# A change to a kernel

A Trainium2 kernel in raw Bass. Each change is traced through the code before it is run; then its result is given, and at the end why.

## The inputs

The reference program's inputs, by name, type and shape:

~~~text
L0_attn_X: float32 [4, 1024, 128]
L0_attn_Wq: float32 [128, 1024]
L0_attn_Wk: float32 [128, 1024]
L0_attn_Wv: float32 [128, 1024]
L0_attn_Wpost: float32 [1024, 128]
L0_ffn_router_w: float32 [8, 128]
L0_ffn_w1: float32 [8, 128, 256]
L0_ffn_w2: float32 [8, 256, 128]
L0_c: float32 [4, 128]
L0_wmod: float32 [128, 768]
L1_attn_Wq: float32 [128, 128]
L1_attn_Wk: float32 [128, 128]
L1_attn_Wv: float32 [128, 128]
L1_attn_Wo: float32 [128, 128]
L1_ffn_gate_w: float32 [8, 128]
L1_ffn_w1: float32 [8, 128, 128]
L1_ffn_b1: float32 [8, 128]
L1_ffn_w2: float32 [8, 128, 128]
L1_ffn_b2: float32 [8, 128]
L1_ffn_w3: float32 [8, 128, 128]
L1_ffn_b3: float32 [8, 128]
L1_ffn_sw1: float32 [256, 128]
L1_ffn_sw2: float32 [256, 128]
L1_ffn_sw3: float32 [128, 256]
L1_c: float32 [4, 128]
L1_wmod: float32 [128, 768]
L2_attn_wq: float32 [128, 32]
L2_attn_bq: float32 [32]
L2_attn_wqc: float32 [32, 0]
L2_attn_bqc: float32 [0]
L2_attn_wqr: float32 [128, 128]
L2_attn_bqr: float32 [128]
L2_attn_wkv: float32 [128, 32]
L2_attn_bkv: float32 [32]
L2_attn_wkr: float32 [128, 128]
L2_attn_bkr: float32 [128]
L2_attn_wkc: float32 [32, 0]
L2_attn_bkc: float32 [0]
L2_attn_wv: float32 [32, 128]
L2_attn_bv: float32 [128]
L2_attn_wo: float32 [128, 128]
L2_attn_bo: float32 [128]
L2_ffn_ln_gamma: float32 [128]
L2_ffn_ln_beta: float32 [128]
L2_ffn_abel_w: float32 [128, 128]
L2_ffn_abel_b: float32 [128]
L2_ffn_moe_gate_w: float32 [128, 8]
L2_ffn_moe_gate_b: float32 [8]
L2_ffn_ew1: float32 [8, 128, 256]
L2_ffn_eb1: float32 [8, 256]
L2_ffn_ew2: float32 [8, 256, 128]
L2_ffn_eb2: float32 [8, 128]
L2_ffn_gens: float32 [3, 128, 128]
L2_ffn_gc_w: float32 [256, 1]
L2_ffn_gc_b: float32 [1]
L2_c: float32 [4, 128]
L2_wmod: float32 [128, 768]
L3_attn_Wq_w: float32 [128, 128]
L3_attn_Wq_b: float32 [128]
L3_attn_Wk_w: float32 [128, 128]
L3_attn_Wk_b: float32 [128]
L3_attn_Wv_w: float32 [128, 128]
L3_attn_Wv_b: float32 [128]
L3_attn_Wo_w: float32 [128, 128]
L3_attn_Wo_b: float32 [128]
L3_attn_Ww_w: float32 [16, 128]
L3_attn_Ww_b: float32 [16]
L3_attn_Wr_w: float32 [16, 128]
L3_attn_Wr_b: float32 [16]
L3_ffn_gate_w: float32 [8, 128]
L3_ffn_gate_b: float32 [8]
L3_ffn_w1: float32 [8, 512, 128]
L3_ffn_b1: float32 [8, 512]
L3_ffn_w2: float32 [8, 128, 512]
L3_ffn_b2: float32 [8, 128]
L3_c: float32 [4, 128]
L3_wmod: float32 [128, 768]
~~~

## The kernel

This version passes the check below. Parts that the changes do not touch are left out, as marked.

~~~python
from contextlib import ExitStack
import concourse.bass as bass
from concourse import mybir
F32 = mybir.dt.float32
F32R = mybir.dt.float32r
BF16 = mybir.dt.bfloat16
I32 = mybir.dt.int32
U32 = mybir.dt.uint32
ALU = mybir.AluOpType
ACT = mybir.ActivationFunctionType
AX = mybir.AxisListType.X
P = 128
BATCH = 4
SEQ = 1024
# ... lines 15 to 18 left out
CH = 512
# ... lines 20 to 27 left out
def load_and_modulation(nc, t, sem, d):
# ... lines 29 to 33 left out
    with ExitStack() as ctx:
# ... lines 35 to 42 left out
        with nc.Block() as block:
            @block.sync
            def _(sp):
# ... lines 46 to 51 left out
                sp.dma_start(t.ident[:], d["ident"]).then_inc(s_once, 16)
# ... lines 53 to 80 left out
def norm_transpose(nc, t, sem, name, layer, shift, scale, load=None):
    add = not t.first
# ... lines 83 to 92 left out
    STEPS = 6
# ... lines 94 to 219 left out
def route(nc, t, sem, name, src, router, bias, kind):
# ... lines 221 to 226 left out
    shape = [P, NT, EXPERTS]
    with ExitStack() as ctx:
        def sb(n, s, dt=F32):
            return ctx.enter_context(nc.sbuf_tensor(f"{name}_{n}", s, dt))
        lg, rest = sb("lg", shape), sb("rest", shape)
# ... lines 232 to 238 left out
        with nc.Block() as block:
# ... lines 240 to 263 left out
            def _(dve):
# ... lines 265 to 282 left out
                last = None
                for i in range(NT):
                    last = dve.max(top[:, i], lg[:, i])
# ... lines 286 to 290 left out
                for i in range(NT):
                    last = dve.max_index(where[:, i], top[:, i], lg[:, i])
# ... lines 293 to 318 left out
def experts(nc, t, sem, name, src, acc, hid, w1_d, w2_d, b1_d, b2_d, act_fn, gate_at):
    parts = hid // (2 * P)
# ... lines 321 to 332 left out
    with ExitStack() as ctx:
        def sb(n, s, dt=F32):
            return ctx.enter_context(nc.sbuf_tensor(f"{name}_{n}", s, dt))
# ... lines 336 to 346 left out
        with nc.Block() as block:
            @block.sync
            def _(sp):
# ... lines 350 to 357 left out
                with sp.Fori(0, EXPERTS // 2 - 1) as i:
                    for k in range(2):
                        sp.wait_ge(s_y, (2 * i + k + 1) * NCH * parts + 2)
# ... lines 361 to 364 left out
            def _(pe):
                def up(i, u, part):
# ... lines 367 to 369 left out
                    pe.wait_ge(s_h, i * units * parts + n + 1)
# ... lines 371 to 380 left out
                def down(i, u, part):
                    k, n = u // NCH, u * parts + part
                    pe.wait_ge(s_h, i * units * parts + n + 3)
# ... lines 384 to 400 left out
            def _(act):
                act.sem_inc(s_g, 2)
                with act.Fori(0, EXPERTS // 2) as i:
                    for u in range(units):
                        k = u // NCH
                        for part in range(parts):
                            n = u * parts + part
                            act.wait_ge(s_up, i * units * parts + n + 1)
                            if act_fn is None:
                                act.wait_ge(s_h, i * units * parts + n + 1)
                                act.activation(relu[:, n % 2], up_ps[n % 2], ACT.Relu).then_inc(s_relu, 1)
                            else:
                                act.wait_ge(s_y, i * units * parts + n + 1)
# ... lines 414 to 423 left out
            def _(dve):
# ... lines 425 to 427 left out
                def square(i, u, part):
                    n = u * parts + part
                    dve.wait_ge(s_relu, i * units * parts + n + 1)
                    dve.wait_ge(s_y, i * units * parts + n + 1)
                    dve.scalar_tensor_tensor(h[:, n % 2], up_ps[n % 2], 0.0, relu[:, n % 2], ALU.max,
                                             ALU.mult).then_inc(s_h, 1)
                def weigh(i, u):
                    dve.wait_ge(s_y, i * units * parts + (u + 1) * parts + 2)
# ... lines 436 to 469 left out
def open_gates(nc, t, sem, name, d, ctx, router, bias=None, norm=None):
# ... lines 471 to 476 left out
    with nc.sbuf_tensor(f"{name}_sel_f32", [P, 2 * EXPERTS, P], F32) as sel:
        def load(sp):
# ... lines 479 to 481 left out
            if bias is not None:
                sp.dma_start(bias_sb[:], bias.broadcast_to((P, EXPERTS))).then_inc(s, 16)
        if norm is not None:
            norm(load)
        with nc.Block() as block:
# ... lines 487 to 495 left out
            def _(dve):
                dve.wait_ge(s, 48 if bias is None else 64)
                dve.tensor_copy(t.ident_bf[:], t.ident[:]).then_inc(s_k, 1)
# ... lines 499 to 529 left out
        def sb(n, s, dt=F32):
            return ctx.enter_context(nc.sbuf_tensor(f"{name}_{n}", s, dt))
# ... lines 532 to 648 left out
        def sb(n, s, dt=F32):
            return ctx.enter_context(nc.sbuf_tensor(f"{name}_{n}", s, dt))
# ... lines 651 to 716 left out
def matrix_exponentials(nc, t, sem, d):
    s_in, s_v, s_mm = sem("expm_loaded"), sem("expm_vector_steps"), sem("expm_products")
    s_sq = sem("expm_squarings")
    FIRST = 22
    shape = [P, 2 * ROTATIONS, P]
    with ExitStack() as ctx:
        def sb(n, s, dt=F32):
            return ctx.enter_context(nc.sbuf_tensor(f"expm_{n}", s, dt))
# ... lines 725 to 732 left out
        ps = t.PS[:, 0:2, :].rearrange("p b f -> p (b f)")[:, 0:2 * ROTATIONS * P].rearrange("p (m f) -> p m f", f=P)
        with nc.Block() as block:
            @block.sync
            def _(sp):
                sp.dma_start(b1[:], d["L2_gens"]).then_inc(s_in, 16)
                sp.dma_start(table[:], d["expm_table"]).then_inc(s_in, 16)
            @block.tensor
            def _(pe):
                def products(left, right):
                    for m in range(ROTATIONS):
                        pe.matmul(ps[:, 2 * m, :], left[:, 2 * m + 1, :], right[:, 2 * m, :], start=True, stop=True)
                        last = pe.matmul(ps[:, 2 * m + 1, :], left[:, 2 * m, :], right[:, 2 * m + 1, :],
                                         start=True, stop=True)
                    last.then_inc(s_mm, 1)
                pe.wait_ge(s_v, 2)
                for m in range(ROTATIONS):
                    last = pe.matmul(ps[:, m, :], ones[:], a[:, 2 * m, :], start=True, stop=True)
                last.then_inc(s_mm, 1)
# ... lines 751 to 766 left out
            def _(dve):
# ... lines 768 to 773 left out
                dve.wait_ge(s_in, 32)
# ... lines 775 to 780 left out
                done(dve.tensor_tensor(cand[:], cand[:], table[:, 1:2, :].broadcast_to(cand.shape), ALU.mult))
                done(dve.tensor_reduce(inv[:], cand[:], AX, ALU.max))
# ... lines 783 to 788 left out
                for j in range(3):
                    done(dve.tensor_scalar(diag[:, j], t.ident[:], TAYLOR[3 * j], None, ALU.mult))
                def bracket(j, out):
                    done(dve.scalar_tensor_tensor(out[:], b1[:], TAYLOR[3 * j + 1],
                                                  diag[:, j:j + 1].broadcast_to(shape), ALU.mult, ALU.add))
# ... lines 794 to 820 left out
def norm_features(nc, t, sem, xn, d):
    s_in, s_one = sem("n2_loaded"), sem("n2_ones_ready")
    s_mean, s_c, s_sq = sem("n2_means"), sem("n2_centred"), sem("n2_squares")
    s_var, s_v, s_sd, s_xn = sem("n2_variances"), sem("n2_vector_steps"), sem("n2_deviation"), sem("n2_normalised")
    with ExitStack() as ctx:
        def sb(n, s, dt=F32):
            return ctx.enter_context(nc.sbuf_tensor(f"n2_{n}", s, dt))
# ... lines 828 to 831 left out
        with nc.Block() as block:
            @block.sync
            def _(sp):
                sp.dma_start(affine[:], d["L2_norm"]).then_inc(s_in, 16)
# ... lines 836 to 865 left out
            def _(dve):
# ... lines 867 to 877 left out
                dve.wait_ge(s_in, 16)
# ... lines 879 to 896 left out
def mix(nc, t, sem, xn, d):
    s_in, s_w = sem("m2_loaded"), sem("m2_mix_weights_ready")
    s_p, s_a, s_m = sem("m2_products"), sem("m2_abel_ready"), sem("m2_moe_ready")
    s_z, s_g, s_v = sem("m2_mix_logits"), sem("m2_mix_gates"), sem("m2_vector_steps")
    with ExitStack() as ctx:
        def sb(n, s, dt=F32):
            return ctx.enter_context(nc.sbuf_tensor(f"m2_{n}", s, dt))
# ... lines 904 to 906 left out
        with nc.Block() as block:
            @block.sync
            def _(sp):
                sp.dma_start(wa[:], d["L2_abel_w"]).then_inc(s_in, 16)
                sp.dma_start(ba[:], d["L2_abel_b"]).then_inc(s_in, 16)
                sp.dma_start(mw[:], d["L2_mix_w"]).then_inc(s_in, 16)
                sp.dma_start(mb[:], d["L2_mix_b"].broadcast_to((P, 1))).then_inc(s_in, 16)
            @block.tensor
            def _(pe):
# ... lines 916 to 922 left out
                pe.wait_ge(s_in, 64)
# ... lines 924 to 935 left out
            def _(act):
# ... lines 937 to 941 left out
                act.wait_ge(s_in, 64)
# ... lines 943 to 951 left out
            def _(dve):
                dve.wait_ge(s_in, 64)
# ... lines 954 to 987 left out
HEADS = 16
HD = P // HEADS
def attention3(nc, t, sem, d):
    Q, K, V, W, R = 0, P, 2 * P, 3 * P, 3 * P + HEADS
    COLS = 3 * P + 2 * HEADS
    s_in, s_p, s_qkv = sem("a3_loaded"), sem("a3_projected"), sem("a3_biased")
# ... lines 994 to 996 left out
    with ExitStack() as ctx:
        def sb(n, s, dt=F32):
            return ctx.enter_context(nc.sbuf_tensor(f"a3_{n}", s, dt))
# ... lines 1000 to 1008 left out
        def load(sp):
            sp.dma_start(w[:], d["L3_qkvwr"]).then_inc(s_in, 16)
            sp.dma_start(bias[:], d["L3_qkvwr_b"].broadcast_to((P, COLS))).then_inc(s_in, 16)
            sp.dma_start(wo[:], d["L3_wo"]).then_inc(s_in, 16)
            sp.dma_start(bo[:], d["L3_bo"]).then_inc(s_in, 16)
        norm_transpose(nc, t, sem, "a3", 3, SHIFT_A, SCALE_A, load)
        with nc.Block() as block:
            @block.tensor
            def _(pe):
                pe.wait_ge(s_in, 64)
# ... lines 1019 to 1023 left out
                for s in range(BATCH):
                    pe.wait_ge(s_o, s + 1)
                    for half in range(2):
# ... lines 1027 to 1029 left out
                        for i in range(4):
                            j = 4 * half + i
                            mm = pe.transpose(t.PS[:, 4 + half, i * P:(i + 1) * P],
                                              o[:, s % 2, j * P:(j + 1) * P], t.ident[:])
# ... lines 1034 to 1050 left out
            def _(dve):
# ... lines 1052 to 1057 left out
                def by_head(ap):
                    return ap.rearrange("p i (h e) -> p i h e", e=HD)
                dve.wait_ge(s_in, 64)
# ... lines 1061 to 1068 left out
                for half, buf in ((0, prod), (1, sv)):
# ... lines 1070 to 1072 left out
                    last = dve.tensor_reduce(n2[:, tl], by_head(sq), AX, ALU.add)
                done(last)
# ... lines 1075 to 1081 left out
                done(dve.tensor_tensor(by_head(qkv[:, :, Q:V]), by_head(qkv[:, :, Q:V]),
                                       rec[:].unsqueeze(3).broadcast_to((P, NT, 2 * HEADS, HD)), ALU.mult))
                done(dve.tensor_tensor(by_head(qkv[:, :, V:W]), by_head(qkv[:, :, V:W]),
                                       qkv[:, :, W:R].unsqueeze(3).broadcast_to((P, NT, HEADS, HD)), ALU.mult))
                def finish(s):
# ... lines 1087 to 1090 left out
                    done(dve.tensor_reduce(out, sv[:].rearrange("p s f -> p f s"), AX, ALU.add))
                    tl = slice(s * TILES, (s + 1) * TILES)
                    out4 = out.rearrange("p (i h e) -> p i h e", h=HEADS, e=HD)
                    dve.tensor_tensor(out4, out4, qkv[:, tl, R:COLS].unsqueeze(3).broadcast_to((P, TILES, HEADS, HD)),
# ... lines 1095 to 1099 left out
                for s in range(BATCH):
                    q = qkv[:, s * TILES:(s + 1) * TILES, Q:K]
                    for s2 in range(BATCH):
                        last = dve.tensor_tensor(prod[:, s2].rearrange("p (i f) -> p i f", f=P), q,
                                                 qkv[:, s2 * TILES:(s2 + 1) * TILES, K:V], ALU.mult)
                    done(last)
                    if s:
                        dve.wait_ge(s_sv, s)
                    dve.tensor_reduce(score[:], prod[:].rearrange("p s (h e) -> p (s h) e", e=HD), AX,
# ... lines 1109 to 1121 left out
            def _(pool):
                FIRST, EACH = 9, 3
                for s in range(BATCH):
                    pool.wait_ge(s_s, s + 3)
                    pool.wait_ge(s_v, FIRST + 2 + EACH * s)
                    pool.tensor_tensor(sv[:].rearrange("p s (h e) -> p (s h) e", e=HD),
                                       qkv[:, :, V:W].rearrange("p i (h e) -> p i h e", e=HD),
                                       bcast(score[:], HD), ALU.mult).then_inc(s_sv, 1)
def causal_attention(nc, t, sem, name, layer, w_d, rows, rope_d, bias_d, down_d, scale):
    J, GROUPS = 4, HEADS // 4
    ITS = BATCH * GROUPS
    STEPS = 12
    LAG, RING, STACKS = 2, 4, 3
    ROWS, K9 = 64, HD + 1
    WIDTH = [512, 384, 256, 128, 512, 512, 512, 512, 512, 384, 256, 128]
    biased = bias_d is not None
    def keys_of(s):
        return (0, s) if s < 4 else (1, s - 4)
# ... lines 1140 to 1146 stand in the diff
        return WIDTH[s] > CH // 2 and s not in (0, 4)
    events = []
    def prologue(b, k):
        if k < 4:
            events.append(("R", b, k // 2, k % 2))
        elif k == 4:
            if biased:
# ... lines 1154 to 1160 left out
    for it in range(-1, ITS):
        for s in range(STEPS):
            x = it * STEPS + s - LAG
            for p in range(2):
                events.append(("Q", it, s, p))
                if x >= 0 and (p == 0 or halved(x % STEPS)):
                    events.append(("W", x, p))
            if s in (3, STEPS - 1) and it + 1 < ITS:
                events.append(("M", it + 1, int(s > 3)))
            if x >= 0:
                if x % STEPS in (3, STEPS - 1):
                    events.append(("A", 2 * (x // STEPS) + int(x % STEPS == STEPS - 1)))
            if x >= 1 and (x - 1) % STEPS in (3, STEPS - 1):
                events.append(("H", 2 * ((x - 1) // STEPS) + int((x - 1) % STEPS == STEPS - 1)))
# ... lines 1175 to 1180 left out
            b, g = divmod(it, GROUPS)
# ... lines 1182 to 1187 left out
    for x in (ITS * STEPS - 2, ITS * STEPS - 1):
        events.extend([("W", x, p) for p in range(2) if p == 0 or halved(x % STEPS)])
# ... lines 1190 to 1192 left out
    at_s, at_t = {}, {}
    ns = nt = 0
    for e in events:
        if e[0] == "Q":
            if e[1] + 1 < ITS:
                at_s["S", e[1] + 1, e[2], e[3]] = ns
# ... lines 1199 to 1203 left out
        elif e[0] in ("R", "H", "Y"):
            at_s[e] = ns
            ns += 1
        elif e[0] in ("D", "V", "N", "O"):
            at_t[e] = nt
            nt += 1
# ... lines 1210 to 1215 stand in the diff
    s_ld = [sem(f"{name}_stacks_loaded_{k}") for k in range(STACKS)]
    s_mr = [sem(f"{name}_maxima_placed_{c}") for c in range(2)]
    s_sp = sem(f"{name}_parts_written")
    s_ro, s_ge = sem(f"{name}_rotated"), sem(f"{name}_gelu")
    s_hi, s_lo = sem(f"{name}_high_parts"), sem(f"{name}_low_parts")
    s_rx, s_rc = sem(f"{name}_rotary_products"), sem(f"{name}_sums_inverted")
# ... lines 1222 to 1239 stand in the diff
        pair_ps = [t.PS[:, 2 * k:2 * k + 2, :] for k in range(2)]
        bank_ps = [t.PS[:, 4 + k, :] for k in range(3)]
        at_ps = t.PS[:, 7, :]
# ... lines 1243 to 1249 stand in the diff
                sp.dma_start(bd[:], bias_d[1]).then_inc(s_in, 16)
        LOADED = 16 * (6 if biased else 3)
        norm_transpose(nc, t, sem, name, layer, SHIFT_A, SCALE_A, load)
        with nc.Block() as block:
            @block.sync
            def _(sp):
                sp.wait_ge(s_ones, 2)
                for e in events:
                    if e[0] == "L":
                        it = e[1]
# ... lines 1260 to 1277 stand in the diff
                                         qs[row + 2:row + 4, it % STACKS].bitcast(F32)).then_inc(s_ld[it % STACKS], 16)
                    elif e[0] == "N":
                        _, it, c = e
                        k = 2 * it + c
                        sp.wait_ge(s_tf, at_t[e] + 1)
                        for h in range(2):
                            for p in range(2):
                                row = ROWS * h + 4 * HD
                                sp.dma_start(qs[row:row + 2, it % STACKS, p, c * CH:(c + 1) * CH].bitcast(F32)
# ... lines 1287 to 1289 left out
            def _(pool):
                pool.memset(ks[:].bitcast(F32), 1.0).then_inc(s_ones, 1)
                pool.memset(qs[:].bitcast(F32), 0.0).then_inc(s_ones, 1)
                pool.memset(vst[:], 1.0).then_inc(s_cst, 1)
                for e in events:
                    if e[0] == "R":
                        _, b, c, r = e
                        k = 4 * b + 2 * c + r
                        pool.wait_ge(s_sf, at_s[e] + 1)
# ... lines 1299 to 1302 left out
                    elif e[0] == "G":
                        b = e[1]
                        for c in range(2):
                            for r in range(2):
                                part = slice(c * CH, (c + 1) * CH)
                                pool.wait_ge(s_hi, 4 * b + 2 * c + r + 1)
                                pool.tensor_tensor(low[:, r, part], rot[:, r, part], high[:, r, part].bitcast(F32),
                                                   ALU.subtract).then_inc(s_lo, 1)
                    elif e[0] == "M":
# ... lines 1312 to 1324 stand in the diff
                                           ALU.subtract).then_inc(s_mx, 1)
                    elif e[0] == "Q" and e[1] >= 0 and e[3] == 1 and masked(e[2]):
                        _, it, s, _ = e
                        pool.wait_ge(s_tf, at_t["T", it, s, 3] + 1)
                        part = probs[:, (it * STEPS + s) % RING, :, 0:P]
                        pool.affine_select(part, part, [[0, J], [1, P]], ALU.is_ge, 0.0, base=0,
                                           channel_multiplier=-1).then_inc(s_mk, 1)
            @block.tensor
            def _(pe):
                def pair(e):
                    n = at_s[e]
                    if n >= 2:
                        pe.wait_ge(s_sf, n - 1)
                    return pair_ps[n % 2]
                def bank(e):
                    m = at_t[e]
                    if m >= 3:
                        pe.wait_ge(s_tf, m - 2)
                    return bank_ps[m % 3]
                def quad(it, s, p):
# ... lines 1345 to 1360 stand in the diff
                        if s in (0, 4) and p == 0:
                            pe.wait_ge(s_mr[c], 64 * (it + 1))
                        for h in range(2):
                            tp = bank(("T", it, s, 2 * p + h))
                            r = ROWS * h
                            pe.matmul(tp[:, 0:WIDTH[s]], ks[r:r + ROWS, it % STACKS, p, kt * P:(kt + 1) * P],
                                      qs[r:r + ROWS, it % STACKS, p, (c + 1) * CH - WIDTH[s]:(c + 1) * CH],
# ... lines 1368 to 1374 stand in the diff
                        quad(*e[1:])
                    elif e[0] == "W":
                        it, s = divmod(e[1], STEPS)
                        b, g = divmod(it, GROUPS)
# ... lines 1379 to 1383 left out
                        if half == 0:
                            pe.wait_ge(s_tf, at_t["T", it, s, 3] + 1)
                            if masked(s):
# ... lines 1387 to 1389 left out
                        q1 = CH // 2 if halved(s) and not half else WIDTH[s]
                        for j in range(J):
                            mm = pe.matmul(at_ps[32 * j:32 * j + 32, CH - WIDTH[s] + q0:CH - WIDTH[s] + q1],
                                           vst[:, b % 2, kt, (g * J + j) * K9:(g * J + j) * K9 + 32],
                                           probs[:, e[1] % RING, j, q0:q1], start=(kt == 0),
                                           stop=(s in (3, STEPS - 1)), skip_group_check=True)
                        if q1 == WIDTH[s]:
                            mm.then_inc(s_pv, 1)
                    elif e[0] == "N":
                        _, it, c = e
                        pe.wait_ge(s_mx, 4 * it + 2 * c + 2)
                        pe.transpose(bank(e)[0:8 * J, 0:P],
                                     nms[:, it % 2, c].bitcast(F32).rearrange("q h p k i -> q (h p k i)"),
                                     t.ident[:]).then_inc(s_tq, 1)
                    elif e[0] == "H":
# ... lines 1405 to 1407 left out
                        for i in range(4):
                            mm = pe.transpose(ps[:, 0, i * P:(i + 1) * P], at[:, i * P:(i + 1) * P], t.ident[:])
                        mm.then_inc(s_sq, 1)
                    elif e[0] == "R":
                        _, b, c, r = e
                        ps = pair(e)
                        x = t.HT[:, b * SEQ + c * CH:b * SEQ + (c + 1) * CH]
# ... lines 1415 to 1417 left out
                    elif e[0] == "D":
                        _, b, c = e
                        pe.matmul(bank(e)[0:32, :], wd[:], t.HT[:, b * SEQ + c * CH:b * SEQ + (c + 1) * CH],
                                  start=True, stop=True).then_inc(s_tq, 1)
                    elif e[0] == "V":
                        _, b, c = e
                        if biased:
                            pe.wait_ge(s_tf, at_t["D", b, 1] + 1)
                        ps = bank(e)
                        for i in range(4 * c, 4 * c + 4):
                            out = ps[:, (i % 4) * P:(i % 4 + 1) * P]
                            if biased:
                                mm = pe.matmul(out, latent[0:33, i * P:(i + 1) * P], w[0:33, 4, :], start=True, stop=True)
                            else:
                                mm = pe.matmul(out, t.HT[:, b * SEQ + i * P:b * SEQ + (i + 1) * P], w[:, 4, :],
                                               start=True, stop=True)
                        mm.then_inc(s_tq, 1)
                    elif e[0] == "O":
                        _, b, c = e
                        pe.wait_ge(s_sf, at_s["H", 2 * GROUPS * (b + 1) - 1] + 1)
                        ps = bank(e)
                        for i in range(4):
                            mm = pe.transpose(ps[:, i * P:(i + 1) * P], o[:, b % 2, 4 * c + i, :], t.ident[:])
                        mm.then_inc(s_tq, 1)
                    elif e[0] == "Y":
                        _, b, c = e
                        pe.wait_ge(s_tf, at_t["O", b, c] + 1)
                        pe.matmul(pair(e)[:, 0, :], w[:, 5, :], o_t[:, c * CH:(c + 1) * CH], start=True,
                                  stop=True).then_inc(s_sq, 1)
# ... lines 1447 to 1453 stand in the diff
                for e in events:
                    if e[0] == "Q" and e[1] >= 0:
                        _, it, s, p = e
                        x = it * STEPS + s
                        if p == 0 and x >= RING:
                            act.wait_ge(s_pv, x - RING + 1)
                        for j in (2 * p, 2 * p + 1):
                            act.activation(probs[:, x % RING, j, 0:WIDTH[s]], filled(("T", it, s, j))[:, 0:WIDTH[s]],
                                           ACT.Exp, scale=scale).then_inc(s_tf, 1)
                    elif e[0] == "A":
                        k = e[1]
                        it, c = divmod(k, 2)
                        act.wait_ge(s_pv, it * STEPS + (STEPS if c else 4))
                        if k:
                            act.wait_ge(s_sq, at_s["H", k - 1] + 1)
                        act.activation(at[:], at_ps, ACT.Copy).then_inc(s_at, 1)
                    elif e[0] == "N":
# ... lines 1471 to 1475 left out
                        act.activation(nmt[:, k % 2, :], ps[0:8 * J, 0:P], ACT.Copy).then_inc(s_tf, 1)
# ... lines 1477 to 1479 left out
                        if b:
                            act.wait_ge(s_tq, at_t["V", b - 1, 1] + 1)
                        act.activation(latent[0:32, c * CH:(c + 1) * CH], ps[0:32, :], ACT.Gelu,
                                       bias=bd[:, 0:1]).then_inc(s_tf, 1)
                    elif e[0] == "G":
# ... lines 1485 to 1491 stand in the diff
                                part = slice(c * CH, (c + 1) * CH)
                                act.wait_ge(s_ro, k)
                                if biased:
                                    act.activation(rot[:, r, part], rot[:, r, part], ACT.Gelu).then_inc(s_ge, 1)
                                    act.wait_ge(s_ge, k)
                                act.activation(high[:, r, part], rot[:, r, part], ACT.Copy).then_inc(s_hi, 1)
                    elif e[0] == "V":
                        _, b, c = e
                        ps = filled(e)
                        if b >= 2:
                            act.wait_ge(s_pv, (b - 1) * GROUPS * STEPS)
                        for i in range(4 * c, 4 * c + 4):
                            a = act.activation(vst[:, b % 2, i, 0:HEADS * K9].rearrange("p (h e) -> p h e", e=K9)[:, :, 0:HD], ps[:, (i % 4) * P:(i % 4 + 1) * P]
                                               .rearrange("p (h e) -> p h e", e=HD), ACT.Copy)
                        a.then_inc(s_tf, 1)
                    elif e[0] == "O":
                        _, b, c = e
                        ps = filled(e)
                        if b:
                            act.wait_ge(s_sq, at_s["Y", b - 1, c] + 1)
                        act.activation(o_t[:, c * CH:(c + 1) * CH], ps, ACT.Copy).then_inc(s_tf, 1)
# ... lines 1513 to 1520 stand in the diff
                    dve.wait_ge(s_sq, at_s[e] + 1)
                    return pair_ps[at_s[e] % 2]
                inverted = 0
                for e in events:
                    if e[0] == "Q" and e[1] + 1 < ITS:
                        it, s, p = e[1] + 1, e[2], e[3]
                        i, _, place = tile_of(s)
# ... lines 1528 to 1539 stand in the diff
                        b, g = divmod(it, GROUPS)
                        if b >= 2 and g == 0 and c == 0:
                            dve.wait_ge(s_tq, at_t["O", b - 2, 1] + 1)
                        got = filled(e)[:, 0, :].rearrange("p (i j e) -> p i j e", j=J, e=32)
                        dve.reciprocal(rec[:, k % 2], got[:, :, :, HD]).then_inc(s_rc, 1)
                        inverted += 1
                        dve.wait_ge(s_rc, inverted)
                        dst = o[:, b % 2, 4 * c:4 * c + 4, g * J * HD:(g + 1) * J * HD]
                        dve.tensor_tensor(dst.rearrange("p i (j e) -> p i j e", e=HD), got[:, :, :, 0:HD],
                                          rec[:, k % 2].unsqueeze(3).broadcast_to((P, 4, J, HD)), ALU.mult).then_inc(s_sf, 1)
                    elif e[0] == "R":
# ... lines 1551 to 1556 left out
                        if biased:
                            dve.scalar_tensor_tensor(cosx[:, k % 2], ps[:, 0, :], bias[:, 2 * r:2 * r + 1], rope[:, 0, part],
                                                     ALU.add, ALU.mult).then_inc(s_rx, 1)
                            dve.scalar_tensor_tensor(sinx[:, k % 2], ps[:, 1, :], bias[:, 2 * r + 1:2 * r + 2],
                                                     rope[:, 1, part], ALU.add, ALU.mult).then_inc(s_sf, 1)
                        else:
                            dve.tensor_tensor(cosx[:, k % 2], ps[:, 0, :], rope[:, 0, part], ALU.mult).then_inc(s_rx, 1)
                            dve.tensor_tensor(sinx[:, k % 2], ps[:, 1, :], rope[:, 1, part], ALU.mult).then_inc(s_sf, 1)
                    elif e[0] == "Y":
                        _, b, c = e
                        ps = filled(e)
                        dve.tensor_scalar(t.YT[:, b * SEQ + c * CH:b * SEQ + (c + 1) * CH], ps[:, 0, :],
                                          bias[:, 5:6] if biased else 0.0, t.MOD[:, layer, GATE_A, b:b + 1],
                                          ALU.add, ALU.mult).then_inc(s_sf, 1)
def attention1(nc, t, sem, d):
    causal_attention(nc, t, sem, "a1", 1, d["L1_attn_w"], d, d["L1_rope"], None, None, HD ** -0.5)
def attention2(nc, t, sem, d):
    causal_attention(nc, t, sem, "a2", 2, d["L2_attn_w"], d, d["L2_rope"], (d["L2_attn_b"], d["L2_latent_b"]),
                     d["L2_down"], HD ** -0.5)
def attention0(nc, t, sem, d):
    WIDE = 64
    PAIRS = HEADS // 2
    NS, NB = 8, 16
# ... lines 1580 to 1593 left out
    s_sp = sem("a0_inverse_sums_copied")
    s_at = sem("a0_heads_normalised")
    s_ge, s_y, s_yt, s_z = sem("a0_gelu"), sem("a0_output"), sem("a0_gated"), sem("a0_input_added")
    with ExitStack() as ctx:
        def sb(n, s, dt=F32):
            return ctx.enter_context(nc.sbuf_tensor(f"a0_{n}", s, dt))
        wqk, wv, wo = sb("wqk", [P, 2, 2, P]), sb("wv", [P, P]), sb("wo", [P, PAIRS, P])
        ones = sb("ones", [P, WIDE])
        hb = sb("hb", [P, SEQ])
        qs, kh, kl = (sb(n, [P, 2, SEQ], F32R) for n in ("qs", "kh", "kl"))
        vst = sb("vst", [P, TILES, P])
        probs = [sb(f"p{c}", [P, 2, 4, SEQ]) for c in range(2)]
        nmax, sums, rec = sb("nmax", [P, 2 * NS]), sb("sums", [P, 2, NS]), sb("rec", [P, 2, NS])
# ... lines 1607 to 1609 left out
        at = sb("at", [P, PAIRS, SEQ])
# ... lines 1611 to 1614 left out
        for kt in range(TILES):
            weighed = [("W", kt - 1)] if kt else []
            first += [("B", kt), ("S", kt)] + weighed
            second += [("B", kt)] + ([("P", kt)] + weighed if kt < 4 else
                                     [("S", 2 * kt - 8)] + weighed + [("S", 2 * kt - 7)])
# ... lines 1620 to 1627 left out
        with nc.Block() as block:
# ... lines 1629 to 1640 left out
            def _(pool):
# ... lines 1642 to 1644 left out
                with pool.Fori(0, BATCH * PAIRS) as it:
                    for c in range(2):
                        pool.wait_ge(s_rc, it * 2 + c + 2)
                        pool.wait_ge(s_rb, it * 2 + c + 1)
                        pool.tensor_tensor(diag[:], t.ident[:].unsqueeze(1).broadcast_to((P, NS, P)),
                                           bcast(rec[:, c], P), ALU.mult).then_inc(s_dg, 1)
            @block.tensor
            def _(pe):
                def project(J, k, offset):
                    if k == 0:
                        pe.wait_ge(s_wq, 16 * (J + 1))
                    h, r = k // 2, k % 2
                    if k < 2:
                        pe.wait_ge(s_P, J * 2 * NS + 2)
                    else:
                        pe.wait_ge(s_lo, J * 4 + k - 1)
# ... lines 1661 to 1664 left out
                def score(J, c, n):
                    j, i = n // 4, n % 4
                    if c == 0 and n < 2:
                        pe.wait_ge(s_lo, J * 4 + n + 3)
                    pe.wait_ge(s_P, J * 2 * NS + NS * c + n + 1)
                    q = qs[:, j, (4 * c + i) * P:(4 * c + i + 1) * P]
# ... lines 1671 to 1687 left out
                def blocks(it, c, kt):
# ... lines 1689 to 1691 left out
                    for j in range(2):
# ... lines 1693 to 1695 left out
                        for i in range(4):
                            mm = pe.transpose(blk_ps[j][:, i * P:(i + 1) * P],
                                              probs[c][:, j, i, kt * P:(kt + 1) * P], t.ident[:])
# ... lines 1699 to 1704 left out
                with pe.Fori(0, BATCH) as b:
                    with pe.Fori(0, PAIRS) as p:
                        it = b * PAIRS + p
                        after = ((it + 1) // PAIRS) % BATCH * SEQ
# ... lines 1709 to 1743 left out
            def _(act):
                def split_high(J, k):
                    h, r = k // 2, k % 2
                    act.wait_ge(s_pj, J * 4 + k + 1)
                    dst = (qs, kh)[r][:, h, :]
                    act.activation(dst, score_ps[r], ACT.Copy, scale=scale if r == 0 else 1.0).then_inc(s_hi, 1)
                def exponentiate(J, c, n):
                    j, i = n // 4, n % 4
                    act.wait_ge(s_mx, J * 2 * NS + NS * c + n + 1)
                    act.activation(probs[c][:, j, i, :], score_ps[n % 2], ACT.Exp,
                                   bias=nmax[:, NS * c + n:NS * c + n + 1],
# ... lines 1755 to 1761 left out
                with act.Fori(0, BATCH) as b:
                    act.wait_ge(s_vp, b * PAIRS * 2 + 1)
                    act.activation(hb[:], t.HT[:, bass.ds(b * SEQ, SEQ)], ACT.Copy).then_inc(s_hb, 1)
                    with act.Fori(0, PAIRS) as p:
# ... lines 1766 to 1769 left out
                        for c in range(2):
                            U = 2 * it + c
                            for what, n in orders[c]:
# ... lines 1773 to 1779 left out
                                elif what == "S" and c == 0:
# ... lines 1781 to 1784 left out
                                elif what == "S":
# ... lines 1786 to 1793 left out
            def _(dve):
                def split_low(J, k):
                    h, r = k // 2, k % 2
                    dve.wait_ge(s_hi, J * 4 + k + 1)
                    if r == 0:
                        rows = qs[WIDE:, h, :]
                        dve.scalar_tensor_tensor(rows, score_ps[0][WIDE:], scale, rows.bitcast(F32), ALU.mult,
# ... lines 1801 to 1804 left out
                def maximum(J, c, n):
                    dve.wait_ge(s_S, J * 2 * NS + NS * c + n + 1)
                    dve.tensor_reduce(nmax[:, NS * c + n:NS * c + n + 1], score_ps[n % 2], AX, ALU.max,
                                      negate=True).then_inc(s_mx, 1)
# ... lines 1809 to 1813 left out
                def normalise(it, p, c):
                    dve.wait_ge(s_rb, it * 2 + c + 2)
                    dve.wait_ge(s_at, it * 2 + c + 1)
                    dve.tensor_copy(spread[:], rec_ps).then_inc(s_sp, 1)
                    dve.wait_ge(s_sp, it * 2 + c + 1)
# ... lines 1819 to 1830 left out
                with dve.Fori(0, BATCH) as b:
                    with dve.Fori(0, PAIRS) as p:
# ... lines 1833 to 1836 left out
                        for c in range(2):
                            U = 2 * it + c
                            for what, n in orders[c]:
# ... lines 1840 to 1850 left out
                                elif what == "S" and c == 0:
                                    maximum(it, 1, n)
                                elif what == "S":
# ... lines 1854 to 1856 left out
                    for c in range(2):
                        y = t.YT[:, bass.ds(b * SEQ + c * CH, CH)]
                        dve.tensor_tensor(y, t.PS[:, 6 + c, :], t.HT[:, bass.ds(b * SEQ + c * CH, CH)],
                                          ALU.add).then_inc(s_z, 1)
                    for c in range(2):
                        dve.wait_ge(s_z, b * 2 + c + 1)
                        y = t.YT[:, bass.ds(b * SEQ + c * CH, CH)]
                        dve.tensor_scalar(y, y, t.MOD[:, 0, GATE_A, bass.ds(b, 1)], None, ALU.mult).then_inc(s_yt, 1)
def program(nc, d, out):
    with ExitStack() as ctx:
        def sb(name, shape, dt=F32):
            return ctx.enter_context(nc.sbuf_tensor(name, shape, dt))
        in_use = []
        def sem(name):
            in_use.append(nc.alloc_semaphore(name))
            return in_use[-1]
# ... lines 1873 to 1880 left out
        t.ident, t.ident_bf = sb("ident", [P, P]), sb("ident_bf", [P, P], BF16)
# ... lines 1882 to 1888 left out
def layout(inputs):
# ... lines 1890 to 1898 left out
    out["ident"] = np.eye(P, dtype=np.float32)
# ... lines 1900 to 1984 left out
~~~

## The check

Each version is built for the chip and then run in the instruction-level simulator with its race detector on. The run must end, and the outputs must be finite and agree with the reference within bounds. A version can fail by a data race, a semaphore race, a deadlock, NaN or inf, wrong values, a read of memory that it has not written, or a refusal by the build. The simulator fills memory that was never written with NaN and refuses most reads of bytes that still belong to an earlier tile. The race detector takes semaphore waits and drains, with what follows from them, as order. Queue order serves between TensorE's matmuls and transposes, except in the row-tile case below; on another engine it does not order a compute instruction's write after an earlier compute instruction's read, whatever the distance. It also counts as data races, when nothing orders them, two engines on one PSUM bank and 32-partition quadrant, reads included; two matmuls from different row tiles of one tiling mode into one bank and quadrant; and two Pool instructions in which different Q7 cores both read or both write the same 16 partitions, the cores being counted from each operand's start partition. A wait on an engine's compute instruction covers its earlier compute instructions. Most reads of SBUF or PSUM bytes last written under another tensor's name are refused, padding included.

## Change 1, to the kernel above

~~~diff
--- before.py
+++ after.py
@@ -1140,7 +1140,7 @@
     def tile_of(s):
         if s < 4:
             return 3 - s, 0, 0
-        return (s, 0, 1) if s < 8 else (15 - s, CH, 2)
+        return (s, 0, 2) if s < 8 else (15 - s, CH, 3)
     def masked(s):
         return s < 4 or s >= 8
     def halved(s):
@@ -1210,6 +1210,7 @@
     s_in, s_cst, s_ones = sem(f"{name}_loaded"), sem(f"{name}_constants"), sem(f"{name}_ones_set")
     s_sq, s_sf = sem(f"{name}_pairs_filled"), sem(f"{name}_pairs_taken")
     s_tq, s_tf = sem(f"{name}_banks_filled"), sem(f"{name}_banks_taken")
+    s_nm = sem(f"{name}_maxima_cleared")
     s_mj, s_mx = sem(f"{name}_maxima_joined"), sem(f"{name}_maxima_split")
     s_pv, s_mk = sem(f"{name}_values_weighted"), sem(f"{name}_probabilities_masked")
     s_at = sem(f"{name}_heads_copied")
@@ -1222,18 +1223,18 @@
     with ExitStack() as ctx:
         def sb(n, s, dt=F32):
             return ctx.enter_context(nc.sbuf_tensor(f"{name}_{n}", s, dt))
-        split = nc.dram_tensor(f"{name}_split", [2, 2, 2 * GROUPS, 4, 2 * HD, SEQ], F32, kind="Internal").ap()
+        split = nc.dram_tensor(f"{name}_split", [2, 2, 2 * GROUPS, 2, 2 * HD, SEQ], F32, kind="Internal").ap()
         w, rope = sb("w", [P, 6, P]), sb("rope", [P, 2, SEQ])
         bias, wd, bd = sb("bias", [P, 6]), sb("wd", [P, 32]), sb("bd", [32, 1])
         rot = sb("rot", [P, 2, SEQ])
         high, low = sb("high", [P, 2, SEQ], F32R), sb("low", [P, 2, SEQ], F32R)
         cosx, sinx = sb("cosx", [P, 2, CH]), sb("sinx", [P, 2, CH])
         latent = sb("latent", [33, SEQ])
-        mask_f, mask, ident_bf = sb("maskf", [P, P]), sb("mask", [P, P], BF16), sb("identb", [P, P], BF16)
+        mask = sb("mask", [P, P])
         qs, ks = sb("qs", [P, STACKS, 2, SEQ], F32R), sb("ks", [P, STACKS, 2, SEQ], F32R)
         vst = sb("vst", [P, 2, TILES, HEADS * K9 + ROWS - K9])
         probs = sb("p", [P, RING, J, CH])
-        nm, nms = sb("nmax", [P, 2, 3, J, 4]), sb("nmaxs", [P, 2, 2, 2, 2, 2, 4], F32R)
+        nm, nms = sb("nmax", [P, 2, 5, J, 4]), sb("nmaxs", [P, 2, 2, 2, 2, 2, 4], F32R)
         nmt = sb("nmaxt", [8 * J, 2, P], F32R)
         at, rec = sb("at", [P, CH]), sb("rec", [P, 2, 4, J])
         o, o_t = sb("o", [P, 2, TILES, P]), sb("ot", [P, SEQ])
@@ -1243,7 +1244,7 @@
         def load(sp):
             sp.dma_start(w[:], w_d).then_inc(s_in, 16)
             sp.dma_start(rope[:], rope_d).then_inc(s_in, 16)
-            sp.dma_start(mask_f[:], rows["causal"]).then_inc(s_in, 16)
+            sp.dma_start(mask[:], rows["causal"]).then_inc(s_in, 16)
             if biased:
                 sp.dma_start(bias[:], bias_d[0]).then_inc(s_in, 16)
                 sp.dma_start(wd[:], down_d).then_inc(s_in, 16)
@@ -1260,18 +1261,22 @@
                         b, g = divmod(it, GROUPS)
                         if g == 0:
                             sp.wait_ge(s_lo, 4 * (b + 1))
-                            for r, parts in ((0, (high, high, low, low)), (1, (high, low, high, low))):
-                                for k, part in enumerate(parts):
+                            for r in range(2):
+                                for k, part in enumerate((high, low)):
                                     sp.dma_start(split[b % 2, r, :, k], part[:, r].bitcast(F32)).then_inc(s_sp, 16)
-                            sp.wait_ge(s_sp, 128 * (b + 1))
+                            sp.wait_ge(s_sp, 64 * (b + 1))
                         if it >= STACKS:
                             sp.wait_ge(s_tq, at_t["T", it - STACKS, STEPS - 1, 3] + 1)
-                        for r, stack in ((0, qs), (1, ks)):
-                            for h in range(2):
-                                row = ROWS * h
-                                sp.dma_start(stack[row:row + 4 * HD, it % STACKS].bitcast(F32),
-                                             split[b % 2, r, 2 * g + h].rearrange("k (e p) f -> (k e) p f", p=2)
-                                             ).then_inc(s_ld[it % STACKS], 16)
+                        for h in range(2):
+                            q, k = split[b % 2, :, 2 * g + h]
+                            row = ROWS * h
+                            for part in range(2):
+                                sp.dma_start(qs[row + 2 * part * HD:row + 2 * (part + 1) * HD, it % STACKS].bitcast(F32),
+                                             q[part].rearrange("(e p) f -> e (p f)", p=2).unsqueeze(0)
+                                             .broadcast_to((2, HD, 2 * SEQ))).then_inc(s_ld[it % STACKS], 16)
+                            sp.dma_start(ks[row:row + 4 * HD, it % STACKS].bitcast(F32),
+                                         k.rearrange("k (e p) f -> (k e) (p f)", p=2).unsqueeze(0)
+                                         .broadcast_to((2, 2 * HD, 2 * SEQ))).then_inc(s_ld[it % STACKS], 16)
                         for h in range(2):
                             row = ROWS * h + 4 * HD
                             sp.dma_start(qs[row:row + 2, it % STACKS].bitcast(F32),
@@ -1312,13 +1317,10 @@
                         _, it, c = e
                         k = 2 * it + c
                         done = 2 * k
-                        if c:
-                            pool.wait_ge(s_mj, it + 1)
-                        else:
-                            pool.wait_ge(s_sf, at_s["S", it, 3, 1] + 1)
+                        pool.wait_ge(s_mj, 3 * it + 2 * c + 1)
                         if it >= 2:
                             pool.wait_ge(s_tq, at_t["N", it - 2, c] + 1)
-                        whole = nm[:, it % 2, c].rearrange("q (p h) i -> q h p i", h=2)
+                        whole = nm[:, it % 2, 1 + c].rearrange("q (p h) i -> q h p i", h=2)
                         pool.tensor_copy(nms[:, it % 2, c, :, :, 0], whole).then_inc(s_mx, 1)
                         pool.wait_ge(s_mx, done + 1)
                         pool.tensor_tensor(nms[:, it % 2, c, :, :, 1], whole, nms[:, it % 2, c, :, :, 0].bitcast(F32),
@@ -1345,16 +1347,13 @@
                     new = it + 1
                     if new < ITS:
                         if s == 0 and p == 0:
-                            pe.wait_ge(s_ld[new % STACKS], 96 * (new // STACKS + 1))
+                            pe.wait_ge(s_ld[new % STACKS], 128 * (new // STACKS + 1))
                         i, k0, _ = tile_of(s)
                         ps = pair(("S", new, s, p))
                         for h in range(2):
                             r = ROWS * h
                             mm = pe.matmul(ps[:, h, 0:WIDTH[s]], qs[r:r + ROWS, new % STACKS, p, i * P:(i + 1) * P],
-                                           ks[r:r + ROWS, new % STACKS, p, k0:k0 + WIDTH[s]], start=True, stop=not masked(s))
-                        if masked(s):
-                            for h in range(2):
-                                mm = pe.matmul(ps[:, h, WIDTH[s] - P:WIDTH[s]], ident_bf[:], mask[:], start=False, stop=True)
+                                           ks[r:r + ROWS, new % STACKS, p, k0:k0 + WIDTH[s]], start=True, stop=True)
                         mm.then_inc(s_sq, 1)
                     if it >= 0:
                         c, kt = keys_of(s)
@@ -1368,7 +1367,7 @@
                                       start=True, stop=True).then_inc(s_tq, 1)
                 pe.wait_ge(s_in, LOADED)
                 pe.wait_ge(s_ones, 2)
-                pe.wait_ge(s_cst, 4 if biased else 3)
+                pe.wait_ge(s_cst, 2 if biased else 1)
                 weighed = 0
                 for e in events:
                     if e[0] == "Q":
@@ -1447,7 +1446,7 @@
             @block.scalar
             def _(act):
                 act.wait_ge(s_in, LOADED)
-                act.wait_ge(s_cst, 4 if biased else 3)
+                act.wait_ge(s_cst, 2 if biased else 1)
                 def filled(e):
                     act.wait_ge(s_tq, at_t[e] + 1)
                     return bank_ps[at_t[e] % 3]
@@ -1485,7 +1484,7 @@
                         b = e[1]
                         if b:
                             for it in range(b * GROUPS - STACKS, b * GROUPS):
-                                act.wait_ge(s_ld[it % STACKS], 96 * (it // STACKS + 1))
+                                act.wait_ge(s_ld[it % STACKS], 128 * (it // STACKS + 1))
                         for c in range(2):
                             for r in range(2):
                                 k = 4 * b + 2 * c + r + 1
@@ -1513,8 +1512,8 @@
             @block.vector
             def _(dve):
                 dve.wait_ge(s_in, LOADED)
-                dve.tensor_copy(mask[:], mask_f[:]).then_inc(s_cst, 1)
-                dve.tensor_copy(ident_bf[:], t.ident[:]).then_inc(s_cst, 1)
+                dve.memset(nm[:], 3e38).then_inc(s_nm, 1)
+                dve.wait_ge(s_nm, 1)
                 if biased:
                     dve.memset(latent[32:33, :], 1.0).then_inc(s_cst, 1)
                 def filled(e):
@@ -1528,12 +1527,23 @@
                         if s == 0 and p == 0 and it >= 2:
                             dve.wait_ge(s_mx, 4 * (it - 1))
                         ps = filled(("S", it, s, p))
-                        dve.tensor_reduce(nm[:, it % 2, place, 2 * p:2 * p + 2, i % 4], ps[:, :, 0:WIDTH[s]], AX, ALU.max,
-                                          negate=True).then_inc(s_sf, 1)
-                        if s == STEPS - 1 and p == 1:
+                        rest = WIDTH[s] - P if masked(s) else WIDTH[s]
+                        if rest:
+                            last = dve.tensor_reduce(nm[:, it % 2, place, 2 * p:2 * p + 2, i % 4], ps[:, :, 0:rest], AX,
+                                                     ALU.max, negate=True)
+                        if masked(s):
+                            for h in range(2):
+                                last = dve.tensor_tensor_reduce(ps[:, h, rest:rest + P], ps[:, h, rest:rest + P], mask[:], -1.0,
+                                                                3e38, ALU.add, ALU.min,
+                                                                nm[:, it % 2, place + 1, 2 * p + h, i % 4:i % 4 + 1])
+                        last.then_inc(s_sf, 1)
+                        if s in (3, STEPS - 1) and p == 1:
                             dve.wait_ge(s_sf, at_s["S", it, s, p] + 1)
-                            dve.tensor_tensor(nm[:, it % 2, 1], nm[:, it % 2, 1], nm[:, it % 2, 2],
-                                              ALU.min).then_inc(s_mj, 1)
+                            for into, other in (((1, 0),) if s == 3 else ((2, 3), (2, 4))):
+                                if other == 4:
+                                    dve.wait_ge(s_mj, 3 * it + 2)
+                                dve.tensor_tensor(nm[:, it % 2, into], nm[:, it % 2, into], nm[:, it % 2, other],
+                                                  ALU.min).then_inc(s_mj, 1)
                     elif e[0] == "H":
                         k = e[1]
                         it, c = divmod(k, 2)
~~~

### Trace

1. Hunks in order.
- `tile_of`: third value is now 0, 2 or 3 (was 0, 1, 2).
- New semaphore `s_nm`.
- `split` axis 4 becomes 2. `mask_f`, the bf16 `mask` and `ident_bf` become one F32 `mask`. `nm` goes from 3 rows to 5.
- The load targets `mask`.
- SP: 4 split writes per batch, `s_sp` 64 per batch. Stack loads are three broadcast DMAs per `h`.
- Pool "M": waits on `s_mj` at `3 * it + 2 * c + 1` and reads row `1 + c`.
- PE: 128 per stack load; the mask matmuls are gone; `s_cst` 1 or 2.
- ACT: `s_cst` 1 or 2, `s_ld` 128.
- DVE: memset of `nm`, then `tensor_tensor_reduce` on the masked block, and new joins.

2. Space. Per partition, `mask_f` 512 + `mask` 256 + `ident_bf` 256 = 1024 bytes become 512. `nm` goes from 2·3·16·4 = 384 to 640 bytes. The net is a saving of 256 bytes.

3. Split layout. HEADS = 16, HD = 8, GROUPS = 4. `split[b % 2, r, :, k]` is [8, 16, 1024], written from `part[:, r]`, [128, 1024]. There are two r and two k, so four DMAs × 16 = 64, which matches `64 * (b + 1)`. All increments up to that total are awaited, so the Trainium skill's DMA page (only the full count means landed) is met.

4. Does each stack row still hold the same part? Old q order was high, high, low, low, eight rows each; old k order was high, low, high, low. New q, part 0: `"(e p) f -> e (p f)"` gives [8, 2048], repeated twice, into rows row..row+15: high, high. Part 1 fills row+16..row+31: low, low. New k: [16, 2048] is high e 0..7 then low e 0..7 (k step 16·1024 = 8 × 2·1024, so it merges), repeated twice over 32 rows: high, low, high, low. Equal to before.

5. Are the DMA shapes acceptable? The destination is [16, 2, 1024] and the source (2, 8, 2048); both have 32768 elements in the same order. The passing split write pairs [128, 1024] in SBUF with a [8, 16, 1024] DRAM pattern whose group step does not merge, so unequal shapes of equal count are taken. The Trainium skill's DMA page warns of an SBUF pattern that steps partitions in a later dim; here the SBUF side is a plain partition slice, and the repeat is on the DRAM side, which that page allows ("A source may repeat"). `q, k = split[...]` unpacks an access pattern with leading size 2; whether that object iterates cleanly is builder behaviour that no printed line shows.

6. Counts on `s_ld`. Per `h`: two q and one k, so six, plus the two `qs[row:row + 2...]` DMAs, eight × 16 = 128. The old count was 4 + 2 = 6, 96, consistent. PE for new = 3: slot 0, 256. ACT's "G" at b = 1 waits for it 1, 2, 3: slot 1 ≥ 128, slot 2 ≥ 128, slot 0 ≥ 256, which covers it 0. So `high` and, through `s_hi`, `low` are rewritten only after batch 0's loads. At b = 2 SP rewrites `split[0]` after `s_lo` 12, which follows batch 1's loads and, on the same slots, batch 0's. Ordered.

7. `s_cst`. Pool's memset of `vst` gives one, the biased `latent` memset another; the two removed copies took two. 3 and 4 become 1 and 2. Does removing them drop an order that others relied on? `mask` is read only on DVE, after `s_in` ≥ LOADED. `t.ident` is loaded in an earlier stage and is not rewritten here. Nothing printed leaned on the copies.

8. PE scores. With no second accumulation the matmul has `stop=True`, and `mm` for h = 1 carries the increment. The h = 0 and h = 1 matmuls come from row tiles 0 and 64 into different banks of the pair. Reuse of a pair waits on `s_sf` ≥ n − 1, the evacuation of n − 2. So no two row tiles share a bank unordered.

9. Masked tiles on DVE. s = 0: tile 3, WIDTH 512, rest 384. `tensor_reduce` reads columns 0:384 into row 0, index 3; the two reduces read 384:512 and write row 1, index 3. s = 3: tile 0, WIDTH 128, rest 0; only row 1, index 0 is written. s = 8: tile 7, k0 = 512, rest 384, so the diagonal block is 896:1024, as the old mask matmul's `WIDTH[s] - P:WIDTH[s]`. s = 11: tile 4, rest 0. `last` is always set, since rest 0 occurs only with masked.

10. Are operands legal? in0 and out are F32 in PSUM, in1 is F32 in SBUF, the accumulator is a [P, 1] slice of `nm`. The PSUM page allows one PSUM input per VectorE instruction and asks 4-byte writes; both hold. In place is exact, same address and step. The bytes written are not read by any later instruction before PE overwrites them behind `s_sf`.

11. Value. (score + mask) × −1, then min from 3e38, gives the negated maximum if scale acts before the reduction, the evident reading of the argument order; this matches `negate=True` in the other reduce. The mask must be finite, since the old version multiplied it by zeros of the identity without NaN.

12. Unwritten entries of `nm`. Row 0 index 0 (s = 3) and row 3 index 0 (s = 11) are never reduced. `dve.memset(nm[:], 3e38)` covers both slots and all five rows, and those entries are never overwritten later, as joins write rows 1 and 2 only. min with 3e38 leaves the other operand. The memset precedes the writes by `dve.wait_ge(s_nm, 1)`.

13. Joins. At s = 3, p = 1: wait `s_sf` for this tile (covering the earlier DVE writes), then row 1 = min(row 1, row 0), `s_mj` = 3it + 1. At s = 11: row 2 with row 3, 3it + 2; wait for `3 * it + 2`; row 2 with row 4, 3it + 3. Pool c = 0 waits 3it + 1 and reads row 1; c = 1 waits 3it + 3 and reads row 2. For it = 0: 1, 3; for it = 15: 46, 48. Row 2 gets tiles 4..7 from s = 4..7, and row 4 the same tiles' diagonals. All agree.

14. Could a write to `nm` at it overtake a read from it − 2 in the same slot? DVE queue order does not serve for that. At s = 0, p = 0 and it ≥ 2, `dve.wait_ge(s_mx, 4 * (it - 1))` awaits all four Pool results of it − 2; Pool awaited `s_mj` 3(it − 2) + 3, so the joins' reads are finished too. Closed, for it = 2 (4) as for it = 15 (56).

15. Deadlock? DVE's added self-waits are on instructions already issued. Pool's c = 0 wait moves from `s_sf` of (3, 1) to the join right behind it, and "M" follows that "Q". No new cycle.

16. PSUM sharing. DVE reads and writes only the pair handed over by `s_sq`; PE fills the other pair meanwhile. ACT uses banks 4 to 7. The increment is on the last reduce, so h = 0's bank is covered as well.

17. Weighing. No fault was found. The riskiest new access is the in-place PSUM reduce with its accumulator into `nm`, closed for order by `last.then_inc(s_sf, 1)` and the wait on `at_s["S", it, s, p] + 1`. What remains is builder acceptance of the unpacked pattern and of the broadcast source. The forecast is a pass.

Verdict before the run: it passes the check (chance of passing: 80 in 100).

### Result

The version passed the check. It also gave the right result on a Trainium2 chip.

## Why change 1 passed

A near version failed with a data race:

~~~text
RaceCondition: Single-core race (core 0)
WRITE(a1_below) without proper synchronization with prior op WRITE(a1_below) which is DVE instruction #2025, but this WRITE is only synchronized with DVE instructions through #2023.
Prior Instruction I-10842 : DVE TENSOR_TENSOR_REDUCE_ADD_MIN out=[dt.bfloat16@a1_below_set:[[256, 128], [1, 128]], dt.float32@a1_nmax_set+19:[[160, 128], [1, 1]]] in=[dt.float32@PS_set+384:[[4096, 128], [1, 128]], dt.float32@a1_mask_set:[[128, 128], [1, 128]], 300000000000000000000000000000000000000, -1] isa_opcode=174 verify=True op_name=TENSOR_TENSOR_REDUCE_ADD_MIN rd1_en=True subdim=0 shape=CustomDveShape.TTSS imm2=0.0 row=1 perf_max=0 stateful=False 
[cut]
~~~

From that version to this one:

~~~diff
--- before.py
+++ after.py
@@ -1231,5 +1231,5 @@
         cosx, sinx = sb("cosx", [P, 2, CH]), sb("sinx", [P, 2, CH])
         latent = sb("latent", [33, SEQ])
-        mask, below = sb("mask", [P, P]), sb("below", [P, 2, P], BF16)
+        mask = sb("mask", [P, P])
         qs, ks = sb("qs", [P, STACKS, 2, SEQ], F32R), sb("ks", [P, STACKS, 2, SEQ], F32R)
         vst = sb("vst", [P, 2, TILES, HEADS * K9 + ROWS - K9])
@@ -1534,6 +1534,6 @@
                         if masked(s):
                             for h in range(2):
-                                last = dve.tensor_tensor_reduce(below[:, h], ps[:, h, rest:rest + P], mask[:], -1.0, 3e38,
-                                                                ALU.add, ALU.min,
+                                last = dve.tensor_tensor_reduce(ps[:, h, rest:rest + P], ps[:, h, rest:rest + P], mask[:], -1.0,
+                                                                3e38, ALU.add, ALU.min,
                                                                 nm[:, it % 2, place + 1, 2 * p + h, i % 4:i % 4 + 1])
                         last.then_inc(s_sf, 1)
~~~

The easiest place to break is the full-size output that `tensor_tensor_reduce` must write although only its accumulator is wanted. Here it goes back into `ps[:, h, rest:rest + P]`. Before the next DVE write to that pair, a chain runs: `last.then_inc(s_sf, 1)`, PE's `pe.wait_ge(s_sf, n - 1)`, new matmuls incrementing `s_sq`, and DVE's `filled` wait. The write-to-write order therefore comes from the pair hand-over the kernel already had.

The near version wrote to `below[:, h]`, one BF16 buffer reused by every masked tile, with no wait of its own. Its prior instruction writes `a1_below_set` at offset 0 and `a1_nmax_set+19`: slot 0, row 1, j 0, index 3, hence an even it (the offset alone does not say which), s = 0, p = 0, h = 0. The flagged writer is not named; likely it is p = 1, h = 0. That tile's pair waits only for the evacuation of fill n − 2, so p = 0's reduce is not covered. This fits "only synchronized with DVE instructions through #2023" against #2025.

The deciding rule, from the check and the message: DVE queue order alone does not order the second write to the same bytes. Whether the near version would go wrong on a chip is not run.

The trace in hindsight. Steps 8, 10 and 16 decided it: the output lands in the pair handed over, and reuse waits on `s_sf` ≥ n − 1. They do not spell out the write-to-write order between two DVE reduces, but the chain they quote supplies it. Recounted: 1024 bytes to 512 and 384 to 640, 64 on `s_sp`, 128 on `s_ld`, joins at 46 and 48 for it = 15, 56 on `s_mx`. Step 5 left open whether the access pattern unpacks, and step 11 guessed the order of scale and reduction and a finite mask; the pass settles that the build takes the pattern and that the values are right.

To carry over. When an added VectorE reduction must also write a full-size result nobody reads, check what orders each such write after the previous one to the same bytes; a scratch buffer reused across tiles needs a wait or an explicit drain between the writes where no wait already passed covers the earlier one, while a PSUM tile already handed back through another engine brings such a wait.
